# A change to a kernel

A Trainium2 kernel in raw Bass. Each change is traced through the code before it is run; then its result is given, and at the end why.

## The inputs

The reference program's inputs, by name, type and shape:

~~~text
L0_attn_x: float32 [1, 4096, 256]
L0_attn_w_in_local: float32 [768, 256]
L0_attn_b_in_local: float32 [768]
L0_attn_w_out_local: float32 [256, 256]
L0_attn_b_out_local: float32 [256]
L0_attn_w_in_global: float32 [768, 256]
L0_attn_b_in_global: float32 [768]
L0_attn_w_out_global: float32 [256, 256]
L0_attn_b_out_global: float32 [256]
L0_ffn_gate_weight: float32 [32, 256]
L0_ffn_e_score_correction_bias: float32 [32]
L0_ffn_experts_gate_up: float32 [32, 256, 256]
L0_ffn_experts_down: float32 [32, 256, 128]
L0_ffn_shared_gate_w: float32 [256, 256]
L0_ffn_shared_up_w: float32 [256, 256]
L0_ffn_shared_down_w: float32 [256, 256]
~~~

## The kernel

This version passes the check below. Parts that the changes do not touch are left out, as marked.

~~~python
from contextlib import ExitStack
import numpy as np
import concourse.bass as bass
from concourse import mybir
F32 = mybir.dt.float32
I32 = mybir.dt.int32
U32 = mybir.dt.uint32
ALU = mybir.AluOpType
ACT = mybir.ActivationFunctionType
X_AXIS = mybir.AxisListType.X
P = 128
D = 256
KC = D // P
T = 4096
NT = T // P
E = 32
I = 128
# ... lines 18 to 33 left out
NB = 224
MAGIC = 0x5F3759DF
FILLER, CHOSEN = -3.0e38, 3.0e38
def positive(eng, sem, value):
    if isinstance(value, int) and value <= 0:
        return
    eng.wait_ge(sem, value)
def by_pairs(eng, n, body):
    body(0, 0)
    body(1, 1)
    with eng.Fori(1, n // 2) as pair:
        body(pair * 2, 0)
        body(pair * 2 + 1, 1)
# ... lines 47 to 52 left out
def pairs_by_two(eng, body, last):
    body(0, 0)
    body(1, 1)
    with eng.Fori(1, NT // 4 - 1) as g:
# ... lines 57 to 73 left out
def build(nc, x_in, gate_t, gate_bias, wgu_in, wdn_in, wsg_in, wsu_in, wsd_in,
          wi_l, bi_l, wo_l, bo_l, wi_g, bi_g, wo_g, bo_g, out):
    ctx = ExitStack()
    with ctx:
        def sb(name, shape, dt=F32):
            return ctx.enter_context(nc.sbuf_tensor(name, shape, dt))
# ... lines 80 to 84 left out
        wgu = sb("wgu", [P, KC, E * 2 * I])
        wdn = sb("wdn", [P, E * D])
# ... lines 87 to 97 left out
        ident = sb("ident", [P, P])
        ones = sb("ones", [P, P])
        before = sb("before", [P, P])
# ... lines 101 to 106 left out
        iota_blk = sb("iota_blk", [P, 2])
        tok6 = sb("tok6", [P, NT])
        magic = sb("magic", [P, 1])
        padt = sb("padt", [P, ROW])
        xres = sb("xres", [P, NT, D])
        mv = sb("mv", [P, NT, 2])
        rstd = sb("rstd", [P, NT])
        newt = sb("newt", [P, 3, NT])
        stats = sb("stats", [P, 6])
        mv4 = sb("mv4", [P, 4, 2])
        stats4 = sb("stats4", [P, 4, 6])
        rstd4 = sb("rstd4", [P, 4])
        xnt = sb("xnt", [P, 2, D])
        ex = sb("ex", [P, 2, E])
        sc = sb("sc", [P, 2, E])
        sfc = sb("sfc", [P, 2, E])
        gmax = sb("gmax", [P, 2, NG + 8 - TOPG])
        msk = sb("msk", [P, 2, E + 8 - TOPK])
        gtop = sb("gtop", [P, 2, 8])
        grep = sb("grep", [P, 2, NG + 8 - TOPG])
        t8 = sb("t8", [P, 2, 8])
        mrep = sb("mrep", [P, 2, E + 8 - TOPK])
        slotm = sb("slotm", [P, 2, E])
        nth = sb("nth", [P, 2, E])
        sel = sb("sel", [P, 3, E])
        cw = sb("cw", [P, 2, E])
        csum = sb("csum", [P, 3, 2])
        slot = sb("slot", [P, 2, E])
        base = sb("base", [P, E])
        idx = sb("idx", [P, 4, 8], I32)
        tbl = sb("tbl", [P, 6, E])
        tcol = sb("tcol", [P, 12])
        etab = sb("etab", [P, 2 * P])
        itab = sb("itab", [1, 4 * P], I32)
        blk = sb("blk", [P, 4, ROW])
        rows = blk
# ... lines 143 to 149 stand in the diff
        dcol = sb("dcol", [P, 4])
        didx = sb("didx", [P, 4], I32)
        ans = sb("ans", [P, 2, TOPK * D])
        PARTS = ((0, 4), (4, TOPK))
        red = sb("red", [P, D])
        two_sums = [yb[:, 2 * j:2 * j + 2, :] for j in range(2)]
        third_sum = [red[:], sg[:].rearrange("p j i -> p (j i)")]
        xn = yb
        xs = blk
        ssg = sb("ssg", [P, 2, SI])
        hsh = sb("hsh", [P, 2, SI])
        diag = ssg[:].rearrange("p j (a b) -> p (j a) b", a=2)
        flat = ans[:].rearrange("p j n -> p (j n)")
# ... lines 163 to 168 stand in the diff
            v = flat[:, at[0]:at[0] + n]
            at[0] += n
            if len(shape) == 2:
                v = v.rearrange("p (a b) -> p a b", a=shape[0])
            return v
        xn2 = sb("xn2", [P, D])[:]
        kt = sb("kt", [P, 2, 2 * P])[:]
        qt = [t[:].rearrange("p j s -> p (j s)").rearrange("p (m n) -> p m n", m=2) for t in (hsh, ssg)]
        ssub = share(HL, SEG)
        pt = share(HL, SEG)
        ot = share(D)
        xn2t = [xbt[:], share(2, D)]
        def rows_t(n):
            return xn2t[n // 2 % 2][:, n % 2, :]
        own_at = TOPK * D * 2 - 4 * P
        assert at[0] <= own_at
        seg_t = flat[:, own_at:own_at + P]
        seg_v = flat[:, own_at + P:own_at + 3 * P]
        seg_ot = flat[:, own_at + 3 * P:own_at + 4 * P]
        seg_qk = yb[:, 0, :].rearrange("p (m s) -> p m s", m=4)
        seg_sub = yb[:, 1:3, :].rearrange("p a (h s) -> p (a h) s", h=HG)
        seg_pt = yb[:, 3, :].rearrange("p (h s) -> p h s", h=HG)
        seg_max = sb("seg_max", [NSEG, HG])
        seg_den = sb("seg_den", [NSEG, HG])
        seg_rden = sb("seg_rden", [NSEG, HG])
        vv = sb("vv", [P, 2, D])
        smax = sb("smax", [P, HL])
        nmax = sb("nmax", [P, HL])
        psum_ = sb("psum_", [P, HL])
        prob = sb("prob", [P, HL, SEG])
        rden = sb("rden", [P, HL])
        selt = sb("selt", [NSEG, P])
        glob = sb("glob", [NSEG, D])
        late = [sb(f"late{t}", [NSEG, P]) for t in range(2)]
        sums_of = [(ans[:, 0, 0:4 * D], ans[:, 0, 4 * D:]), (ans[:, 1, 0:4 * D], ans[:, 1, 4 * D:]),
                   (yb[:].rearrange("p k d -> p (k d)"), vv[:].rearrange("p k d -> p (k d)"))]
        bvb = hsh[:].rearrange("p j s -> p (j s)")[:, 0:2 * KC * NSEG].rearrange("p (k s) -> p k s", k=2 * KC)
        ps = ctx.enter_context(nc.psum_tensor("ps", [P, 8, 512], F32))
# ... lines 207 to 210 left out
        ld_exp = sem("ld_exp")
        padded = sem("padded")
        consts = sem("consts")
        vstep = sem("vector_step")
        vpassed = sem("vector_passed")
        ppassed = sem("pool_passed")
        pstep = sem("pool_step")
        block = ctx.enter_context(nc.Block())
        class RouteSems:
            def __init__(self, n):
                s = lambda name: sem(f"{name}_{n}")
                self.xn = s("rt_xn")
                self.xt = s("rt_xt")
                self.xts = s("rt_xts")
                self.store = [s("rt_store0"), s("rt_store1")]
                self.lg = s("rt_lg")
                self.ex = s("rt_ex")
                self.sel = s("rt_sel")
                self.rk = s("rt_rk")
                self.rkr = s("rt_rkr")
                self.rx = s("rt_rx")
                self.slots = s("rt_slots")
                self.take = s("rt_take")
                self.scat = [s(f"rt_scat{q}") for q in range(4)]
                if n == 0:
                    self.sh_gu = s("sh_gu")
                    self.sh_sg = s("sh_sg")
                    self.sh_h = s("sh_h")
                    self.sh_d = s("sh_d")
                    self.sh_x = s("sh_x")
        class ExpertSems:
            def __init__(self, n):
                self.n = n
                s = lambda name: sem(f"{name}_{n}")
                self.cnt = s("tb_diag")
                self.bc = s("tb_bc")
                self.tab = s("tb_tab")
                self.ld = [s(f"ex_ld{q}") for q in range(4)]
# ... lines 249 to 259 stand in the diff
                self.scat = [s(f"ex_scat{q}") for q in range(4)]
        class CombineSems:
            def __init__(self, n):
                s = lambda name: sem(f"{name}_{n}")
                self.ans = [[s(f"cb_ans{part}_{j}") for j in range(2)] for part in range(2)]
                self.xs = [s(f"cb_xs{q}") for q in range(4)]
                self.gu = s("cb_gu")
                self.sg = s("cb_sg")
                self.h = s("cb_h")
                self.d = s("cb_d")
                self.red = s("cb_red")
                self.part = s("cb_part")
                self.sum = s("cb_sum")
                self.out = s("cb_out")
        class SumSems:
            def __init__(self):
                s = lambda name: sem(f"{name}_0")
                self.ans = [[s(f"cs_ans{part}_{j}") for j in range(3)] for part in range(2)]
                self.four = s("cs_four")
                self.pair = s("cs_pair")
                self.own = s("cs_own")
                self.sum = s("cs_sum")
        R = [RouteSems(n) for n in range(2)]
        X = [ExpertSems(n) for n in range(2)]
        C0, C1 = SumSems(), CombineSems(1)
        m_w = sem("mean_weights")
        row_b = sem("row_biases")
        row_v = sem("row_vector")
        row_p = sem("row_tensor")
        g_v = sem("glob_vector")
        g_p = sem("glob_tensor")
        g_a = sem("glob_scalar")
        late_s = sem("late_select")
        late_p = sem("late_product")
        a_xn = sem("at_xn")
        a_passed = sem("at_passed")
        a_xt = sem("at_xt")
# ... lines 297 to 338 left out
        def load_experts(sp, p):
# ... lines 340 to 342 left out
            for k in range(2):
                sp.dma_start(rows_dram[bass.ds(p * (2 * CAP) + k * CAP, P), :], padt[:]).then_inc(padded, 16)
            sp.dma_start(wdn[:, bass.ds(p * (2 * D), 2 * D)], wdn_in[:, bass.ds(p * (2 * D), 2 * D)]
                         ).then_inc(ld_exp, 16)
            for c in range(KC):
                part = bass.ds(p * (4 * I), 4 * I)
                sp.dma_start(wgu[:, c, part], wgu_in[c][:, part]).then_inc(ld_exp, 16)
        def sp_route(sp, s, more=None):
            def store(i, j):
                sp.wait_ge(s.xts, i + 1)
                sp.dma_start(xnt_dram[bass.ds(i, 1)].rearrange("a p d -> (a p) d"),
                             xnt[:, j, :]).then_inc(s.store[j], 16)
            def pair(p):
# ... lines 356 to 360 left out
            pair(0)
            with sp.Fori(1, NT // 2) as p:
                pair(p)
        def sp_experts(sp, r, s):
            sp.wait_ge(s.tab, 1)
# ... lines 366 to 369 left out
            def body(g, peeled):
                for q in range(4):
                    n = g * 4 + q
                    first = sp.value_load(itab[0:1, bass.ds(n + 2 * P, 1)], min_val=0, max_val=E * CAP - P)
                    if not peeled:
                        sp.wait_ge(s.tx, n - 3)
                        sp.wait_ge(s.pick, n * 2 - 6)
                    sp.dma_start(blk[:, q, :], rows_dram[bass.ds(first, P), :]).then_inc(s.ld[q], 16)
            body(0, True)
            with sp.Fori(1, NB // 4) as g:
                body(g, False)
        def sp_sum(sp, x, s):
            ans_v = answers_dram.rearrange("(n p k) d -> n p (k d)", p=P, k=TOPK)
            for q in range(4):
                sp.wait_ge(x.scat[q], 16 * (NB // 4))
# ... lines 385 to 390 left out
        def sp_combine(sp, x, s, r):
# ... lines 392 to 394 left out
            def load_tokens(i, q):
                sp.dma_start(xs[:, q, 0:D], xnt_dram[bass.ds(i, 1)].rearrange("a p d -> (a p) d")
                             ).then_inc(s.xs[q], 16)
            def load_answers(i, j):
                for k, (a, b) in enumerate(PARTS):
                    positive(sp, s.red, i * 2 - 3 + k)
                    part = slice(a * D, b * D)
                    sp.dma_start(ans[:, j, part], ans_v[bass.ds(i, 1)][:, :, part].rearrange("a p d -> (a p) d")
                                 ).then_inc(s.ans[k][j], 16)
            sp.wait_ge(x.tx, NB)
            sp.wait_ge(x.pick, 2 * NB)
            for q in range(4):
                load_tokens(q, q)
            for q in range(4):
                sp.wait_ge(x.scat[q], 16 * (NB // 4))
            for q in range(2):
                load_answers(q, q % 2)
            with sp.Fori(0, NT // 4 - 1) as g:
                for q in range(4):
                    i = g * 4 + (q + 4)
                    sp.wait_ge(s.gu, i - 3)
# ... lines 416 to 419 left out
        def make_consts(pool):
# ... lines 421 to 429 left out
            pool.affine_select(out=ident[:], in_=ones[:], compare_op=ALU.is_equal, fill=0.0, base=0,
# ... lines 431 to 446 left out
        def pool_route_fours(pool, s):
            def pair(p, q0):
# ... lines 449 to 451 left out
                for m in range(2 * TOPK):
# ... lines 453 to 459 left out
                    pool.indirect_dma_start(
                        out=rows_dram, out_offset=bass.IndirectOffsetOnAxis(ap=idx[:, q, k:k + 1], axis=0),
                        in_=rows[:, q, :], in_offset=None).then_inc(s.scat[q], 16)
            pairs_by_two(pool, lambda p, k: pair(p, 2 * k), NT // 2)
        def pool_route_paced(pool, s):
            def step_of(i, k):
                return ((a_s, i + 1), (a_o, i), (a_qk, i + 3), (a_out, i), (a_v, i + 2), (a_pt, i + 1))[k]
            def pair(p, q0):
# ... lines 468 to 470 left out
                for t in range(2):
                    i = p * 2 + (6 + t)
                    for k in range(TOPK):
# ... lines 474 to 479 left out
                        pool.indirect_dma_start(
                            out=rows_dram, out_offset=bass.IndirectOffsetOnAxis(ap=idx[:, q, k:k + 1], axis=0),
                            in_=rows[:, q, :], in_offset=None).then_inc(s.scat[q], 16)
            with pool.Fori(0, 6) as g:
                pair(g * 2, 0)
                pair(g * 2 + 1, 2)
            for p in range(12, NT // 2):
                pair(p, 2 * (p % 2))
        def pool_experts(pool, s):
            with pool.Fori(0, NB // 4) as g:
                for q in range(4):
                    pool.wait_ge(s.y, g * 4 + (q + 1))
                    pool.sem_inc(s.take, 1)
                    pool.indirect_dma_start(
                        out=answers_dram, out_offset=bass.IndirectOffsetOnAxis(ap=didx[:, q:q + 1], axis=0),
                        in_=yb[:, q, :], in_offset=None, bounds_check=T * TOPK - 1,
                        oob_is_err=False).then_inc(s.scat[q], 16)
        def pool_sum(pool, s):
            for i in range(NT):
                two = sums_of[i % 3][1]
                pool.wait_ge(s.ans[1][i % 3], 16 * (i // 3 + 1))
                pool.tensor_tensor(two[:, 0:D], two[:, 0:D], two[:, D:], ALU.add).then_inc(s.pair, 1)
# ... lines 502 to 516 left out
        def mm(out_, lhs, rhs, start=True, stop=True):
            return nc.tensor.matmul(out_, lhs, rhs, start=start, stop=stop)
        def pe_route_t(pe, s, i, q, bank=RT):
# ... lines 520 to 522 left out
            for c in range(KC):
                m = pe.transpose(ps[:, bank, c * P:(c + 1) * P], xn[:, q, c * P:(c + 1) * P], ident[:])
            m.then_inc(s.xt, 1)
        def pe_route_lg(pe, s, i, q):
            pe.wait_ge(s.xts, i + 1)
            j = q % 2
            for c in range(KC):
                m = mm(ps[:, RT, LG0 + j * E:LG0 + (j + 1) * E], xnt[:, j, c * P:(c + 1) * P], wgate[:, c, :],
# ... lines 531 to 533 left out
        def pe_route_rk(pe, s, p, bank):
            pe.wait_ge(s.sel, p + 1)
            rk = lambda k, n: ps[:, bank, RK0 + k * E:RK0 + (k + n) * E]
            mm(rk(0, 3), before[:], sel[:], stop=False)
            mm(rk(1, 2), ones[:], sel[:, 0:1, :].to_broadcast([P, 2, E]), start=False, stop=False)
            mm(rk(2, 1), ones[:], sel[:, 1, :], start=False).then_inc(s.rk, 1)
        SHARED_GU, SHARED_DN = 0, 2
        FIRST_RT = SHARED_DN + 1
        def pe_shared_gu(pe, s, i, j):
            positive(pe, s.sh_h, i - 1)
            for k in range(4):
                for c in range(KC):
                    m = mm(ps[:, SHARED_GU + j, k * P:(k + 1) * P], wsgu[:, c, k * P:(k + 1) * P],
                           xnt[:, j, c * P:(c + 1) * P], start=(c == 0), stop=(c == KC - 1))
            m.then_inc(s.sh_gu, 1)
        def pe_shared_dn(pe, s, i, j):
            pe.wait_ge(s.sh_h, i + 1)
            positive(pe, s.sh_x, i - 1)
            for c in range(SI // P):
                m = mm(ps[:, SHARED_DN + j, 0:D], hsh[:, j, c * P:(c + 1) * P], wsd[:, c, :],
# ... lines 554 to 560 left out
                            positive(pe, s.ex, p)
                        pe_route_t(pe, s, p * 2 + t, 2 * k + t)
                        pe_route_lg(pe, s, p * 2 + t, 2 * k + t)
            def gate_up(p):
                if pair_exists(p):
                    for t in range(2):
                        pe_shared_gu(pe, s, p * 2 + t, t)
            def body(p, k):
                if isinstance(p, int) and p == 0:
                    pe_route_rk(pe, s, p, VO)
                    pe_shared_gu(pe, s, 1, 1)
                    transposed(1, 1 - k)
                    for t in range(2):
                        pe_shared_dn(pe, s, t, t)
                    gate_up(1)
                    pe.wait_ge(s.rkr, 1)
                    pe_route_rk(pe, s, 1, VO)
                    return
                transposed(p + 1, 1 - k)
                if not (isinstance(p, int) and p == 1):
                    pe.wait_ge(s.rkr, p)
                    pe_route_rk(pe, s, p, VO)
                for t in range(2):
                    pe_shared_dn(pe, s, p * 2 + t, t)
                gate_up(p + 1)
            pe_route_t(pe, s, 0, 0)
            pe_route_t(pe, s, 1, 1, FIRST_RT)
            pe_route_lg(pe, s, 0, 0)
            pe_route_lg(pe, s, 1, 1)
            pe.wait_ge(ld_shared, N_SHARED)
            pe_shared_gu(pe, s, 0, 0)
            pairs_by_two(pe, body, NT // 2)
        def pe_table(pe, s):
            pe.wait_ge(s.cnt, 1)
            for k in range(4):
                m = mm(ps[:, 0, k * P:(k + 1) * P], ones[:], diag[:, k, :])
# ... lines 597 to 612 stand in the diff
                    m = pe.transpose(ps[:, TX + q % 2, c * P:(c + 1) * P], blk[:, q, c * P:(c + 1) * P], ident[:])
                m.then_inc(s.tx, 1)
# ... lines 615 to 641 stand in the diff
        def pe_experts_run(pe, s):
            step = pe_experts(pe, s)
            for n in range(4):
                step(n, n % 4, m=0)
            with pe.Fori(1, NB // 4 - 1) as g:
                for q in range(4):
                    step(g * 4 + q, q)
            for n in range(NB - 4, NB + 2):
                step(n, n % 4, m=0)
        def pe_combine(pe, s):
            def gate_up(i, q):
                pe.wait_ge(s.xs[q], 16 * (i // 4 + 1) if isinstance(i, int) else i * 4 + (16 - 4 * q))
                for k in range(4):
                    for c in range(KC):
                        m = mm(ps[:, q % 2, k * P:(k + 1) * P], wsgu[:, c, k * P:(k + 1) * P],
                               xs[:, q, c * P:(c + 1) * P], start=(c == 0), stop=(c == KC - 1))
                m.then_inc(s.gu, 1)
            def down(i, q):
                j = q % 2
                pe.wait_ge(s.h, i + 1)
                positive(pe, s.sum, i - 3)
                for c in range(SI // P):
                    m = mm(ps[:, 2 + q, 0:D], hsh[:, j, c * P:(c + 1) * P], wsd[:, c, :],
                           start=(c == 0), stop=(c == SI // P - 1))
                m.then_inc(s.d, 1)
            gate_up(0, 0)
            for i in range(3):
                gate_up(i + 1, i + 1)
                down(i, i)
            with pe.Fori(1, NT // 4) as g:
                for q in range(4):
                    gate_up(g * 4 + q, q)
                    down(g * 4 + (q - 1), (q + 3) % 4)
            down(NT - 1, 3)
        def pe_sum(pe, s):
            def body(i, q):
# ... lines 678 to 681 left out
                for k in range(4):
                    m = mm(ps[:, q, 0:D], ident[:], four[:, k * D:(k + 1) * D], start=(k == 0), stop=(k == 3))
                m.then_inc(s.four, 1)
            def mean(i):
                pe.wait_ge(m_w, i // 4 + 1)
                for c in range(KC):
                    m = mm(ps[:, MEANS, c * NSEG + 2 * i:c * NSEG + 2 * i + 2], xres[:, i, c * P:(c + 1) * P],
# ... lines 689 to 707 left out
            def last_means():
                pe.wait_ge(m_w, NT // 4)
                pe.wait_ge(a_xts, 4)
                mm(ps[:, EARLY, 0:NSEG], ones[:], minus_mean[:].rearrange("p n g -> p (n g)")).then_inc(g_p, 1)
# ... lines 712 to 718 left out
        def pe_row(pe):
            pe.wait_ge(row_v, 1)
            for c in range(KC):
                mm(ps[0:NSEG, GL, 0:D], bvb[:, c, :], wol[:, c, :], start=(c == 0), stop=False)
                m = mm(ps[0:NSEG, GL, 0:D], bvb[:, KC + c, :], wog[:, c, :], start=False, stop=(c == KC - 1))
            m.then_inc(row_p, 1)
        def pe_seg_qkv(pe):
            xg = lambda c: seg_t[:, c * NSEG:(c + 1) * NSEG]
            pe.wait_ge(g_v, 1)
            for m_ in range(4):
                for c in range(KC):
                    m = mm(ps[:, GL, m_ * NSEG:(m_ + 1) * NSEG], wig[:, c, m_ * P:(m_ + 1) * P], xg(c),
                           start=(c == 0), stop=(c == KC - 1))
            for c in range(KC):
                m = mm(ps[0:NSEG, GL, D:2 * D], xg(c), wig[:, c, 2 * D:3 * D], start=(c == 0), stop=(c == KC - 1))
            m.then_inc(g_p, 1)
        def pe_seg_scores(pe):
            pe.wait_ge(g_v, 3)
            pe.wait_ge(a_ex, 2)
            for h in range(HG):
                r, c = HDG * (h % 2), h // 2
                m = mm(ps[0:NSEG, GS0 + h % 2, GAT + c * NSEG:GAT + (c + 1) * NSEG], seg_qk[r:r + HDG, c, :],
                       seg_qk[r:r + HDG, 2 + c, :])
            m.then_inc(g_p, 1)
        def pe_seg_prob(pe):
            pe.wait_ge(g_a, 1)
            for h in range(HG):
                m = pe.transpose(ps[0:NSEG, GL, h * NSEG:(h + 1) * NSEG], seg_sub[0:NSEG, h, :],
                                 ident[0:NSEG, 0:NSEG])
            m.then_inc(g_p, 1)
        def pe_seg_mix(pe):
            pe.wait_ge(g_v, 5)
            for h in range(HG):
                m = mm(ps[0:NSEG, GL, D + h * HDG:D + (h + 1) * HDG], seg_pt[0:NSEG, h, :],
                       seg_v[0:NSEG, h * HDG:(h + 1) * HDG])
            m.then_inc(g_p, 1)
        def pe_seg_turn(pe):
            pe.wait_ge(g_v, 6)
            for c in range(KC):
                m = pe.transpose(ps[:, GL, c * NSEG:(c + 1) * NSEG], red[0:NSEG, c * P:(c + 1) * P],
                                 ident[0:NSEG, 0:NSEG])
            m.then_inc(g_p, 1)
        def pe_seg_out(pe):
            pe.wait_ge(g_v, 7)
            for c in range(KC):
                m = mm(ps[0:NSEG, GL, D:2 * D], seg_ot[:, c * NSEG:(c + 1) * NSEG], wog[:, c, :],
                       start=(c == 0), stop=(c == KC - 1))
            m.then_inc(g_p, 1)
        def pe_late(pe):
            pe.wait_ge(g_v, 8)
            pe.wait_ge(late_s, 2)
            for t in range(2):
                m = mm(ps[:, GL, t * D:(t + 1) * D], late[t][:], glob[:])
            m.then_inc(late_p, 1)
        def pe_qk(pe, n, half, done, k, bank=QK):
            pe.wait_ge(a_xts, n)
            positive(pe, a_pts, done)
            for m_ in range(2):
                q = 2 * half + m_
                for c in range(KC):
                    m = mm(ps[:, bank, m_ * 2 * P:(m_ + 1) * 2 * P].rearrange("p (t q) -> p t q", t=2),
# ... lines 780 to 782 left out
        def pe_v(pe, i, n):
            positive(pe, a_vs, i)
            for g in range(2):
                for c in range(KC):
                    for half in range(2):
                        m = mm(ps[half * SEG:(half + 1) * SEG, VO, V0 + g * P:V0 + (g + 1) * P],
                               rows_t(n)[:, c * P + g * SEG:c * P + (g + 1) * SEG],
                               wil[:, c, 2 * D + half * P:2 * D + (half + 1) * P],
                               start=(c == 0), stop=(c == KC - 1))
            m.then_inc(a_v, 1)
        def pe_t2(pe, i, bank=T2, at_=AFTER_S):
# ... lines 794 to 796 left out
            for c in range(KC):
                m = pe.transpose(ps[:, bank, at_ + c * P:at_ + (c + 1) * P], xn2[:, c * P:(c + 1) * P], ident[:])
            m.then_inc(a_xt, 1)
        def pe_out(pe, i):
# ... lines 801 to 803 left out
            for c in range(KC):
                m = mm(ps[:, OUT, D:2 * D], ot[:, c * P:(c + 1) * P], wol[:, c, :],
# ... lines 806 to 809 left out
            else:
                if isinstance(i, int) and i == 2:
                    pe.wait_ge(g_v, 8)
                mm(ps[:, OUT, D:2 * D], selt[:], glob[:], start=False, stop=True).then_inc(a_out, 1)
        def pe_mix(pe, i, j):
# ... lines 815 to 817 left out
            for g in range(2):
                for r in range(4):
                    for half, bank in enumerate((HD, VO)):
                        keys, at_ = slice(half * SEG, (half + 1) * SEG), g * P + r * HDL
                        m = mm(ps[HDL * r:HDL * (r + 1), bank, g * SEG:(g + 1) * SEG],
                               vv[keys, j, at_:at_ + HDL], pt[keys, g * 4 + r, :])
            m.then_inc(a_o, 1)
        def pe_attend(pe, i, j, k, between):
# ... lines 826 to 836 left out
            for c in range(2):
                for g in range(2):
                    for r in range(4):
                        a, b = HDL * r, SEG * g
                        keys = slice(j * P + b, j * P + b + SEG)
                        m = mm(ps[b:b + SEG, r, c * SEG:(c + 1) * SEG], qt[k][a:a + HDL, c, keys],
# ... lines 843 to 863 left out
            for r in range(4):
                for g in range(2):
                    seg = slice(g * SEG, (g + 1) * SEG)
                    m = pe.transpose(ps[:, QK + g, r * SEG:(r + 1) * SEG],
                                     prob[seg, 2 * r:2 * r + 2, :].rearrange("p h k -> p (h k)"), ident[seg, seg])
# ... lines 869 to 918 left out
        def act_route_xt(act, s, i, q, bank=RT):
            j = q % 2
            act.wait_ge(s.xt, i + 1)
            if s is R[0]:
# ... lines 923 to 925 left out
            act.copy(xnt[:, j, :], ps[:, bank, 0:D]).then_inc(s.xts, 1)
        def act_route_ex(act, s, p):
            act.wait_ge(s.lg, p + 1)
            positive(act, s.sel, p)
            act.activation(ex[:], ps[:, RT, LG0:LG0 + 2 * E].rearrange("p (t e) -> p t e", t=2),
                           ACT.Exp, scale=-1.0).then_inc(s.ex, 1)
        def act_route_rows(act, s, p, k):
            for q in (2 * k, 2 * k + 1):
                positive(act, s.scat[q], visits(p, k, 2, 16 * TOPK))
            act.wait_ge(s.xn, p * 2 + 2)
            act.copy(rows[:, 2 * k:2 * k + 2, 0:D], xn[:, 2 * k:2 * k + 2, :]).then_inc(s.rx, 1)
        def act_route(act, s):
            def transposed(p, k):
                if pair_exists(p):
                    for t in range(2):
                        act_route_xt(act, s, p * 2 + t, 2 * k + t)
                    act_route_ex(act, s, p)
            def shared(p):
                for t in range(2):
                    act.wait_ge(s.sh_gu, p * 2 + t + 1)
                    positive(act, s.sh_h, p * 2 + t - 1)
                    act.activation(ssg[:, t, :], ps[:, SHARED_GU + t, 0:SI], ACT.Silu).then_inc(s.sh_sg, 1)
            def body(p, k):
                if isinstance(p, int) and p == 0:
                    act_route_rows(act, s, p, k)
                    shared(p)
                    transposed(p + 1, 1 - k)
                else:
                    shared(p)
                    transposed(p + 1, 1 - k)
                    act_route_rows(act, s, p, k)
            act_route_xt(act, s, 0, 0)
            act_route_xt(act, s, 1, 1, FIRST_RT)
            act_route_ex(act, s, 0)
            pairs_by_two(act, body, NT // 2)
        def act_experts(act, s):
            def xt_copy(n, j):
# ... lines 963 to 981 stand in the diff
            step(3, 1, m=0)
# ... lines 983 to 989 stand in the diff
                act.wait_ge(s.gu, i + 1)
                positive(act, s.h, i - 1)
                act.activation(ssg[:, j, :], ps[:, j, 0:SI], ACT.Silu).then_inc(s.sg, 1)
            by_pairs(act, NT, body)
        def act_exp_table(act, x):
            act.wait_ge(x.h, NB)
            act.activation(sg[:, 0, 0:1], ones[:, 0:1], ACT.Exp)
        def act_late(act):
            for t in range(2):
                act.copy(late[t][:].rearrange("s (g t) -> s g t", g=2),
                         ident[0:NSEG, 2 * t:2 * t + 2].unsqueeze(2).to_broadcast([NSEG, 2, SEG])
                         ).then_inc(late_s, 1)
        def act_seg_exp(act):
            act.wait_ge(g_v, 4)
            act.activation(seg_sub[0:NSEG, 0:HG, :], seg_sub[0:NSEG, HG:2 * HG, :], ACT.Exp,
                           scale=float(HDG) ** -0.5).then_inc(g_a, 1)
        def act_v(act, i, j):
            act.wait_ge(a_v, i + 1)
            positive(act, a_o, i - 1)
            act.copy(vv[:, j, :], ps[:, VO, V0:V0 + D]).then_inc(a_vs, 1)
        def act_qk(act, p, half, k, bank=QK):
            act.wait_ge(a_qk, p * 2 + 1 + half)
            positive(act, a_s, p * 2 - 2 + 2 * half)
            dst = kt if half else qt[k]
            for m_ in range(2):
                b = 2 * half + m_
                a = act.activation(dst[:, m_, :], ps[:, bank, m_ * 2 * P:(m_ + 1) * 2 * P], ACT.Identity,
                                   bias=bil[:, b:b + 1])
            a.then_inc(a_qks, 1)
        def act_heads(act, i):
            act.wait_ge(a_o, i + 1)
            positive(act, a_out, i)
            act.copy(ot.rearrange("p (c q) -> p c q", c=KC), ps[:, HD:VO + 1, 0:P]).then_inc(a_ots, 1)
            act.copy(selt[:].rearrange("s (g t) -> s g t", g=2),
                     ident[0:NSEG, bass.ds(i * 2, 2)].unsqueeze(2).to_broadcast([NSEG, 2, SEG])
                     ).then_inc(a_sel, 1)
        def act_xt(act, i, n, bank=T2, at_=AFTER_S):
            act.wait_ge(a_xt, i + 1)
            positive(act, a_v, i - 3)
            act.copy(rows_t(n), ps[:, bank, at_:at_ + D]).then_inc(a_xts, 1)
        def act_prob(act, i):
            act.wait_ge(a_pt, i + 1)
            positive(act, a_o, i)
            act.copy(pt.rearrange("p (g r) q -> p g (r q)", g=2), ps[:, QK:QK + 2, 0:4 * SEG]).then_inc(a_pts, 1)
# ... lines 1034 to 1095 left out
        def inverse_root(st, var, y, a, b, steps=3):
# ... lines 1097 to 1099 left out
            st.then(v.tensor_scalar(y.bitcast(I32), b.bitcast(I32), -1.0, float(MAGIC), ALU.mult, ALU.add))
# ... lines 1101 to 1103 left out
        def newton(st, y, a, b, steps):
            v = nc.vector
            for _ in range(steps):
                st.then(v.tensor_tensor(b, y, y, ALU.mult))
                st.then(v.scalar_tensor_tensor(out=b, in0=b, scalar=-0.5, in1=a, op0=ALU.mult, op1=ALU.mult))
                st.then(v.scalar_tensor_tensor(out=y, in0=b, scalar=1.5, in1=y, op0=ALU.add, op1=ALU.mult))
        def xtile(i):
            return xres[:, bass.ds(i, 1), :].rearrange("p a d -> p (a d)")
        def mean_of(i):
            return mv[:, bass.ds(i, 1), 0:1].rearrange("p a b -> p (a b)")
# ... lines 1114 to 1125 left out
        def v_norm(v, s, p, k, at):
            positive(v, s.xt, p * 2 - 2)
            positive(v, s.rx, p - 1)
            for t in range(2):
                v.tensor_scalar(xn[:, 2 * k + t, :], xtile(p * 2 + t), mv4[:, at + t, 0:1],
                                rstd4[:, at + t:at + t + 1], ALU.subtract, ALU.mult).then_inc(s.xn, 1)
        def v_route_groups(v, st, s, p):
# ... lines 1133 to 1148 left out
            for t in range(2):
                st.did(v.scalar_tensor_tensor(
                    out=msk[:, t, 0:E].rearrange("p (g e) -> p g e", g=NG),
                    in0=grep[:, t, 0:NG].unsqueeze(2).to_broadcast([P, NG, GS]), scalar=CHOSEN,
                    in1=sfc[:, t, :].rearrange("p (g e) -> p g e", g=NG), op0=ALU.is_equal, op1=ALU.mult))
# ... lines 1154 to 1171 left out
        def v_route_weights(v, st, s, p, k):
            two = slice(2 * k, 2 * k + 2)
            v.wait_ge(s.sel, p + 1)
            st.did(v.tensor_tensor(cw[:], sc[:], sel[:, 0:2, :], ALU.mult))
            for t in range(2):
                st.did(v.tensor_tensor_scan(nth[:, t, :], ones[:, 0:E], sel[:, t, :], 0.0, ALU.mult, ALU.add))
# ... lines 1178 to 1181 left out
            for t in range(2):
                st.did(v.tensor_scalar(rows[:, 2 * k + t, COL_DEST:ROW], nth[:, t, :],
                                       tok6[:, bass.ds(p * 2 + t, 1)], None, ALU.add))
# ... lines 1185 to 1187 left out
            st.did(v.scalar_tensor_tensor(out=rows[:, two, COL_W:COL_W + E], in0=cw[:], scalar=SCALE * HALF,
                                          in1=csum[:, 2, :].unsqueeze(2).to_broadcast([P, 2, E]),
                                          op0=ALU.mult, op1=ALU.mult))
        def v_route_slots(v, st, s, p, k):
            v.wait_ge(s.rkr, p + 1)
            st.then(v.tensor_tensor(slotm[:], sel[:, 0:2, :], slot[:], ALU.mult))
# ... lines 1194 to 1197 left out
        def v_pairs(v, st, body, last, steps, rest=2):
# ... lines 1199 to 1202 left out
            with v.Fori(1, groups) as g:
# ... lines 1204 to 1211 left out
        def v_route(v, st, s):
# ... lines 1213 to 1216 left out
            def hidden(p):
                for t in range(2):
                    v.wait_ge(s.sh_sg, p * 2 + t + 1)
                    positive(v, s.sh_d, p * 2 + t - 1)
                    v.tensor_tensor(hsh[:, t, :], ssg[:, t, :], ps[:, SHARED_GU + t, SI:2 * SI],
                                    ALU.mult).then_inc(s.sh_h, 1)
            def add_shared(p):
                for t in range(2):
                    v.wait_ge(s.sh_d, p * 2 + t + 1)
                    v.scalar_tensor_tensor(out=xtile(p * 2 + t), in0=ps[:, SHARED_DN + t, 0:D], scalar=HALF,
                                           in1=xtile(p * 2 + t), op0=ALU.mult, op1=ALU.add).then_inc(s.sh_x, 1)
# ... lines 1228 to 1268 left out
        def v_table(v, st, r, s):
# ... lines 1270 to 1272 left out
                                    iota_thr[:].unsqueeze(1).to_broadcast([P, E, E]), ALU.is_gt))
            st.then(v.tensor_reduce(nb, cmp_[:], X_AXIS, ALU.add))
            st.then(v.tensor_tensor_scan(cum, ones[:, 0:E], nb, 0.0, ALU.mult, ALU.add))
            for h in range(2):
                ge, start = tbl[:, 3, :], tbl[:, 4, :]
                ecol, scol, fcol = (tcol[:, 3 * h + k:3 * h + k + 1] for k in range(3))
                lcol = tcol[:, 8 + h:9 + h]
                st.then(v.tensor_scalar(ge, cum, iota_blk[:, h:h + 1], None, ALU.is_le))
                st.did(v.tensor_reduce(ecol, ge, X_AXIS, ALU.add))
                st.then(v.tensor_tensor(start, ge, cum, ALU.mult))
                st.then(v.tensor_reduce(scol, start, X_AXIS, ALU.max))
                st.then(v.tensor_tensor(fcol, iota_blk[:, h:h + 1], scol, ALU.subtract))
                st.then(v.tensor_scalar(fcol, fcol, float(P), None, ALU.mult))
                st.then(v.tensor_scalar(tcol[:, 6 + h:7 + h], ecol, float(CAP), None, ALU.mult))
                st.then(v.tensor_tensor(fcol, fcol, tcol[:, 6 + h:7 + h], ALU.add))
                st.then(v.scalar_tensor_tensor(out=start, in0=iota_e[:], scalar=ecol, in1=base[:],
                                               op0=ALU.is_equal, op1=ALU.mult, accum_out=lcol))
                st.then(v.tensor_scalar(lcol, lcol, -2.0 * P, None, ALU.add))
                st.did(v.tensor_tensor(tcol[:, 10 + h:11 + h], fcol, lcol, ALU.subtract))
                st.then(v.tensor_tensor(fcol, fcol, lcol, ALU.min))
                st.then(v.tensor_scalar(fcol, fcol, float(P), None, ALU.add))
                st.then(v.tensor_scalar(fcol, fcol, 0.0, None, ALU.max))
                st.then(v.tensor_scalar(ecol, ecol, float(E - 1), None, ALU.min))
                st.did(v.tensor_scalar(diag[:, h, :], ident[:], ecol, None, ALU.mult))
                st.did(v.tensor_scalar(diag[:, 2 + h, :], ident[:], fcol, None, ALU.mult))
                st.then(v.tensor_scalar(diag_twice[:, h, :], ident[:], tcol[:, 10 + h:11 + h], None, ALU.mult))
            v.sem_inc(s.cnt, 1)
            v.wait_ge(s.bc, 1)
            st.did(v.tensor_copy(etab[:], ps[:, 0, 0:2 * P]))
            st.did(v.tensor_scalar(skip, ps[:, 1, 0:2 * P], iota_blk[:, 0:1], float(NOWHERE),
                                   ALU.is_gt, ALU.mult))
            st.then(v.tensor_copy(itab[:], ps[0:1, 0, :]))
            v.sem_inc(s.tab, 1)
        def v_experts(v, st, s):
            start = st.base + st.n
            st.rebase(start)
# ... lines 1309 to 1315 stand in the diff
                        in1=blk[:, q, col:col + E], op0=ALU.is_equal, op1=ALU.mult,
                        accum_out=out_[:, q:q + 1]).then_inc(s.pick, 1)
            def step(n, q, m=None):
# ... lines 1319 to 1336 stand in the diff
            pick(0, 0)
            pick(1, 1)
            for n in range(4):
                step(n, n % 4, m=0)
            one = 1
            with v.Fori(1, NB // 4 - 1) as g:
                for q in range(4):
                    st.rebase(g * (4 * one) + (start + q - 2))
                    step(g * 4 + q, q)
            st.rebase(start + NB - 4 - 2)
            for n in range(NB - 4, NB + 2):
                step(n, n % 4, m=0)
        def v_sum(v, st, s):
            def own(i):
                v.wait_ge(s.pair, i + 1)
                v.tensor_tensor(xtile(i), sums_of[i % 3][1][:, 0:D], xtile(i), ALU.add).then_inc(s.own, 1)
            def stats_of(i):
                v.wait_ge(s.sum, i + 1)
                st.sync()
                v.sem_inc(vpassed, 1)
                st.did(v.bn_stats(stats[:], xtile(i)))
            def finish_stats(q):
                st.sync()
                v.sem_inc(vpassed, 1)
                st.did(v.bn_aggr(mv4[:, q, :], stats[:]))
            def roots(g, turn):
                a, b = newt[:, 0, 0:4], newt[:, 1, 0:4]
                if turn == 0:
                    st.sync()
                    st.did(v.tensor_copy(mv[:, bass.ds(g * 4, 4), :], mv4[:]))
                    seed(st, mv4[:, :, 1], rstd4[:], a, b)
                else:
                    newton(st, rstd4[:], a, b, 1)
                    if turn == 3:
                        four = slice(g * 4, g * 4 + 4)
                        st.did(v.tensor_copy(rstd[:, four], rstd4[:]))
                        st.then(v.tensor_tensor(share_rstd[:, four, :],
                                                share_of[:].unsqueeze(1).to_broadcast([P, 4, 2]),
                                                rstd4[:].unsqueeze(2).to_broadcast([P, 4, 2]), ALU.mult))
                        v.scalar_tensor_tensor(out=minus_mean[:, four, :], in0=share_rstd[:, four, :], scalar=-1.0,
                                               in1=mv[:, four, 0:1].to_broadcast([P, 4, 2]),
                                               op0=ALU.mult, op1=ALU.mult).then_inc(m_w, 1)
# ... lines 1379 to 1382 left out
            def body(g, q):
# ... lines 1384 to 1395 left out
                elif i == NT:
# ... lines 1397 to 1424 left out
        def v_combine(v, st, s):
            def hidden(i, j):
                v.wait_ge(s.sg, i + 1)
                positive(v, s.d, i - 1)
                v.tensor_tensor(hsh[:, j, :], ssg[:, j, :], ps[:, j, SI:2 * SI], ALU.mult).then_inc(s.h, 1)
            def final(i, q):
                v.wait_ge(s.part, i * 3 + 3)
                v.wait_ge(s.d, i + 1)
                v.scalar_tensor_tensor(out=xtile(i), in0=ps[:, 2 + q, 0:D], scalar=HALF, in1=xtile(i),
                                       op0=ALU.mult, op1=ALU.add).then_inc(s.sum, 1)
# ... lines 1435 to 1450 left out
            with v.Fori(1, NT // 4 - 1) as g:
# ... lines 1452 to 1481 left out
        def v_seg_mix(v):
            v.wait_ge(g_p, 6)
            v.tensor_tensor(red[0:NSEG, :].rearrange("p (h d) -> p h d", h=HG),
                            ps[0:NSEG, GL, D:2 * D].rearrange("p (h d) -> p h d", h=HG),
                            seg_rden[:].unsqueeze(2).to_broadcast([NSEG, HG, HDG]), ALU.mult).then_inc(g_v, 1)
# ... lines 1487 to 1497 left out
        def v_xn2(v, i):
            positive(v, a_xt, i)
            v.tensor_scalar(xn2, xtile(i), mean_of(i), rstd[:, bass.ds(i, 1)],
                            ALU.subtract, ALU.mult).then_inc(a_xn, 1)
# ... lines 1502 to 1504 left out
        def v_attend(v, st, i, between):
# ... lines 1506 to 1512 left out
            v.tensor_scalar(nmax[:], smax[:], -float(HDL) ** -0.5, None, ALU.mult).then_inc(a_max, 1)
# ... lines 1514 to 1520 left out
            v.tensor_tensor(prob[:], ssub, rden[:].unsqueeze(2).to_broadcast([P, HL, SEG]),
                            ALU.mult).then_inc(a_pr, 1)
# ... lines 1523 to 1585 left out
        def _(sp):
# ... lines 1587 to 1598 left out
        def _(pool):
# ... lines 1600 to 1607 left out
        def _(pe):
# ... lines 1609 to 1621 left out
        def _(act):
            act.wait_ge(consts, N_CONST)
            act.activation(sg[:, 0, 0:1], ones[:, 0:1], ACT.Exp)
# ... lines 1625 to 1638 left out
        def _(v):
# ... lines 1640 to 1649 left out
def kernel(L0_attn_x, L0_attn_w_in_local, L0_attn_b_in_local, L0_attn_w_out_local, L0_attn_b_out_local,
# ... lines 1651 to 1656 left out
    arrays = {
# ... lines 1658 to 1660 left out
        "in_gate_up": c(np.asarray(L0_ffn_experts_gate_up).transpose(2, 0, 1)).reshape(KC, P, E * 2 * I),
        "in_down": c(np.asarray(L0_ffn_experts_down).transpose(2, 0, 1)).reshape(I, E * D),
# ... lines 1663 to 1680 left out
~~~

## The check

Each version is built for the chip and then run in the instruction-level simulator with its race detector on. The run must end, and the outputs must be finite and agree with the reference within bounds. A version can fail by a data race, a semaphore race, a deadlock, NaN or inf, wrong values, a read of memory that it has not written, or a refusal by the build. The simulator fills memory that was never written with NaN and refuses most reads of bytes that still belong to an earlier tile.

## Change 1, to the kernel above

~~~diff
--- before.py
+++ after.py
@@ -143,7 +143,6 @@
         xbt = sb("xbt", [P, 2, D])
         sg = sb("sg", [P, 2, I])
         hb = sb("hb", [P, 2, I])
-        hbt = sb("hbt", [P, 2, I])
         yb = sb("yb", [P, 4, D])
         picked = sb("picked", [P, 2, E])
         wcol = sb("wcol", [P, 4])
@@ -163,6 +162,8 @@
         cmp_ = flat[:, 0:E * E].rearrange("p (e j) -> p e j", e=E)
         diag_twice = flat[:, E * E:E * E + 2 * P].rearrange("p (h b) -> p h b", h=2)
         skip = flat[:, E * E + 2 * P:E * E + 4 * P]
+        staged = flat[:, E * E + 4 * P:E * E + 4 * P + 2 * KC * 2 * I].rearrange(
+            "p (j c i) -> p j c i", j=2, c=KC)
         at = [0]
         def share(*shape):
             n = int(np.prod(shape))
@@ -249,11 +250,10 @@
                 self.tx = s("ex_tx")
                 self.xt = s("ex_xt")
                 self.pick = s("ex_pick")
+                self.staged = s("ex_staged")
                 self.gu = s("ex_gu")
                 self.sg = s("ex_sg")
                 self.h = s("ex_h")
-                self.ht = s("ex_ht")
-                self.hts = s("ex_hts")
                 self.d = s("ex_d")
                 self.y = s("ex_y")
                 self.take = s("ex_take")
@@ -597,16 +597,11 @@
             for h in range(2):
                 m = mm(ps[:, 1, h * P:(h + 1) * P], ones[:], diag_twice[:, h, :])
             m.then_inc(s.bc, 1)
-        TX, GU, HT, DN = 0, 2, 4, 6
+        TX, GU, DN = 0, 2, 6
         def pe_experts(pe, s):
-            now = [pe.alloc_register(f"expert_now{j}_{s.n}") for j in range(2)]
-            old = [pe.alloc_register(f"expert_old{j}_{s.n}") for j in range(2)]
+            expert = [pe.alloc_register(f"expert{j}_{s.n}") for j in range(2)]
             pe.wait_ge(s.tab, 1)
             pe.wait_ge(ld_exp, 16 * 3 * (NT // 2))
-            pe.reg_load(now[0], itab[0:1, 0:1])
-            pe.reg_mov(now[1], 0)
-            pe.reg_mov(old[0], 0)
-            pe.reg_mov(old[1], 0)
             def tx(n, q):
                 pe.wait_ge(s.ld[q], 16 * (n // 4 + 1) if isinstance(n, int) else n * 4 + (16 - 4 * q))
                 for c in range(KC):
@@ -615,27 +610,23 @@
             def step(n, q, m=None):
                 j = q % 2
                 if m is None or n < NB:
-                    e = pe.snap(now[j], min_val=0, max_val=E - 1)
+                    pe.wait_ge(s.staged, n + 1)
                     pe.wait_ge(s.xt, n + 1)
-                    for c in range(KC):
-                        g = mm(ps[:, GU + j, 0:2 * I], xbt[:, j, c * P:(c + 1) * P],
-                               wgu[:, c, bass.ds(e * (2 * I), 2 * I)], start=(c == 0), stop=(c == KC - 1))
+                    for half in range(2):
+                        for c in range(KC):
+                            g = mm(ps[:, GU + j, half * P:(half + 1) * P],
+                                   staged[:, j, c, half * I:(half + 1) * I],
+                                   xbt[:, j, c * P:(c + 1) * P], start=(c == 0), stop=(c == KC - 1))
                     g.then_inc(s.gu, 1)
-                if m is None or n + 1 < NB:
-                    pe.reg_mov(old[1 - j], now[1 - j])
-                    pe.reg_load(now[1 - j], itab[0:1, bass.ds(n + 1, 1)])
-                elif n + 1 == NB:
-                    pe.reg_mov(old[1 - j], now[1 - j])
                 if m is None or n >= 2:
-                    e2 = pe.snap(old[j], min_val=0, max_val=E - 1)
-                    pe.wait_ge(s.hts, n - 1)
+                    e = pe.snap(expert[j], min_val=0, max_val=E - 1)
+                    pe.wait_ge(s.h, n - 1)
                     positive(pe, s.y, n - 3)
-                    mm(ps[:, DN + j, 0:D], hbt[:, j, :], wdn[:, bass.ds(e2 * D, D)]).then_inc(s.d, 1)
-                if m is None or 1 <= n < NB + 1:
-                    pe.wait_ge(s.h, n)
-                    pe.transpose(ps[:, HT + 1 - j, 0:P], hb[:, 1 - j, :], ident[:]).then_inc(s.ht, 1)
+                    mm(ps[:, DN + j, 0:D], hb[:, j, :], wdn[:, bass.ds(e * D, D)]).then_inc(s.d, 1)
                 if m is None or n + 2 < NB:
                     tx(n + 2, (q + 2) % 4)
+                if m is None or 1 <= n < NB + 1:
+                    pe.reg_load(expert[1 - j], itab[0:1, bass.ds(n - 1, 1)])
             tx(0, 0)
             tx(1, 1)
             return step
@@ -963,19 +954,29 @@
                 act.wait_ge(s.tx, n + 1)
                 positive(act, s.gu, n - 1)
                 act.copy(xbt[:, j, :], ps[:, TX + j, 0:D]).then_inc(s.xt, 1)
+            expert = [act.alloc_register(f"staged_expert{j}_{s.n}") for j in range(2)]
+            def stage(n, j):
+                e = act.snap(expert[j], min_val=0, max_val=E - 1)
+                positive(act, s.gu, n - 1)
+                act.copy(staged[:, j, :, :], wgu[:, :, bass.ds(e * (2 * I), 2 * I)]).then_inc(s.staged, 1)
             def step(n, j, m=None):
-                if m is None or n < NB:
-                    act.wait_ge(s.gu, n + 1)
-                    positive(act, s.h, n - 1)
-                    act.activation(sg[:, j, :], ps[:, GU + j, 0:I], ACT.Silu).then_inc(s.sg, 1)
-                if m is None or n >= 1:
-                    act.wait_ge(s.ht, n)
-                    positive(act, s.d, n - 2)
-                    act.copy(hbt[:, 1 - j, :], ps[:, HT + 1 - j, 0:P]).then_inc(s.hts, 1)
+                act.wait_ge(s.gu, n + 1)
+                positive(act, s.h, n - 1)
+                act.activation(sg[:, j, :], ps[:, GU + j, 0:P], ACT.Silu).then_inc(s.sg, 1)
                 if m is None or n + 2 < NB:
                     xt_copy(n + 2, j)
+                    stage(n + 2, j)
+                if m is None or n + 3 < NB:
+                    act.reg_load(expert[1 - j], itab[0:1, bass.ds(n + 3, 1)])
+            act.wait_ge(s.tab, 1)
+            act.wait_ge(ld_exp, 16 * 3 * (NT // 2))
+            for j in range(2):
+                act.reg_load(expert[j], itab[0:1, j:j + 1])
             xt_copy(0, 0)
+            stage(0, 0)
             xt_copy(1, 1)
+            stage(1, 1)
+            act.reg_load(expert[0], itab[0:1, 2:3])
             step(0, 0, m=0)
             step(1, 1, m=0)
             step(2, 0, m=0)
@@ -983,7 +984,7 @@
             with act.Fori(2, NB // 2 - 1) as pair:
                 step(pair * 2, 0)
                 step(pair * 2 + 1, 1)
-            for n in range(NB - 2, NB + 1):
+            for n in range(NB - 2, NB):
                 step(n, n % 2, m=0)
         def act_combine(act, s):
             def body(i, j):
@@ -1309,7 +1310,7 @@
             def pick(n, q):
                 v.wait_ge(s.ld[q], 16 * (n // 4 + 1) if isinstance(n, int) else n * 4 + (16 - 4 * q))
                 positive(v, s.pick, n * 2)
-                positive(v, s.h, n - 3)
+                positive(v, s.y, n - 3)
                 for k, (col, out_) in enumerate(((COL_W, wcol), (COL_DEST, dcol))):
                     v.scalar_tensor_tensor(
                         out=picked[:, k, :], in0=iota_e[:], scalar=etab[:, bass.ds(n, 1)],
@@ -1319,18 +1320,16 @@
                 j = q % 2
                 if m is None or n < NB:
                     v.wait_ge(s.sg, n + 1)
-                    positive(v, s.ht, n - 1)
-                    v.wait_ge(s.pick, n * 2 + 2)
-                    v.scalar_tensor_tensor(out=hb[:, j, :], in0=ps[:, GU + j, I:2 * I],
-                                           scalar=wcol[:, q:q + 1], in1=sg[:, j, :],
-                                           op0=ALU.mult, op1=ALU.mult).then_inc(s.h, 1)
+                    positive(v, s.d, n - 1)
+                    v.tensor_tensor(hb[:, j, :], ps[:, GU + j, P:2 * P], sg[:, j, :], ALU.mult).then_inc(s.h, 1)
                 if m is None or n >= 2:
                     k = (q + 2) % 4
                     positive(v, s.scat[k],
                              16 * ((n - 2) // 4) if isinstance(n, int) else n * 4 - (8 + 4 * k))
                     st.did(v.tensor_tensor(didx[:, k:k + 1], dcol[:, k:k + 1], skip[:, bass.ds(n - 2, 1)], ALU.add))
                     v.wait_ge(s.d, n - 1)
-                    v.tensor_copy(yb[:, k, :], ps[:, DN + j, 0:D]).then_inc(s.y, 1)
+                    v.wait_ge(s.pick, n * 2 - 2)
+                    v.tensor_scalar(yb[:, k, :], ps[:, DN + j, 0:D], wcol[:, k:k + 1], None, ALU.mult).then_inc(s.y, 1)
                     st.sync()
                 if m is None or n + 2 < NB:
                     pick(n + 2, (q + 2) % 4)
~~~

### Trace

1. The hunks, in order.
   - `hbt` is dropped (`[P, 2, I]`, 1 KiB per partition).
   - `staged` becomes a view of `flat`, columns `E*E + 4*P` to `+ 2*KC*2*I`, that is 1536 to 2560.
   - `ExpertSems` gains `staged` and loses `ht` and `hts`.
   - `pe_experts`: banks HT 4 and 5 are unused; gate/up is computed transposed from `staged`; down reads `hb`; there is one register pair `expert`.
   - `act_experts`: `stage` copies one expert's slice of `wgu`, the `hbt` copy is gone, and the tail ends at NB-1.
   - `v_experts`: `pick` waits `s.y` in place of `s.h`, `hb` is a plain product, and `wcol` is applied at `yb`.

2. Space and aliasing of `staged`. `flat` has 2·TOPK·D columns. `step_of` has six entries indexed by k in `range(TOPK)`, and `two[:, D:]` adds to D columns, so TOPK = 6 and `flat` has 3072. `skip` ends at 1536, so `cmp_`, `diag_twice` and `skip` do not meet `staged`. `seg_t` begins at `own_at` = 3072 - 512 = 2560, just past its end. The attention views do overlap it, but ACT first waits `s.tab`, which Vector raises after `s.bc`, which PE raises in program order after its earlier work. Answer loads wait for all of `x.scat`, in the printed waits. The region is clear.

3. Operands of the new matmuls. `staged[:, j, c, half*I:(half+1)*I]` is [d, i], stationary, and `xbt[:, j, c*P:(c+1)*P]` is [d, token], moving. The output is [i, token]: gate in columns 0:128, up in 128:256 of bank GU+j. The half-0 accumulation is finished before half 1's start clears the bank's bits, so that is harmless. `hb` is [i, token], so `hb` against `wdn` [i, D] gives [token, D]. `wcol` is per token and multiplies there. The mathematics holds.

4. Are the experts' indices right?
   - ACT: registers hold blocks 0 and 1, `stage(0)` and `stage(1)` use them, then `expert[0]` takes `itab` 2. Step 0 stages block 2 and loads 3 into `expert[1]`; step 1 stages 3. In a middle trip, step 100 stages 102 and loads 103. Step 221 stages 223 and loads `itab` entry 224, inside the 512 entries and unused.
   - PE: step 1 loads `itab` 0 into `expert[0]`, used by step 2 for block 0. Step 224 loads entry 223, used by step 225 for block 223. Both closed.
   - ACT's wait on `ld_exp` is 16·3·16 = 768, matching three DMAs for each of 16 pairs.

5. `pick` and `dcol`. `pick(n+2)` in step n waits `s.y` >= n-1, the count reached by block n-2's `yb` in that same step, so no self-deadlock; it protects `wcol[(n+2)%4]`. The `didx` add now precedes the `s.pick` wait. For block n-2 < 223, `pick(n)` in step n-2 had already waited 2n, which covers it. For block 223 in step 225, the pick of step 221 is older than h(222), and step 224 waited `s.d` >= 223, which needed h(222). The Trainium skill describes VectorE's queue as strict FIFO, and `st.sync` calls lie in between, so this looks ordered; it is not the main risk.

6. Buffers across engines.
   - `xbt` and `staged`: block n+2's copies wait `s.gu` >= n+1, so block n's matmuls are done.
   - `hb[j]` at Vector step n waits `s.d` >= n-1, so block n-2's down matmul is done.
   - DN bank: PE waits `s.y` >= n-3, so block n-4 has been read.
   - `sg[j]`: ACT waits `s.h` >= n-1, so block n-2 has been consumed.
   
   All close.

7. The GU bank. Readers of block n-2 in bank GU+j are ACT's Silu on columns 0:P and Vector's `v.tensor_tensor(hb[:, j, :], ps[:, GU + j, P:2 * P], sg[:, j, :], ALU.mult)`. Does PE step n wait for the second before it rewrites that bank? The removed code had `pe.wait_ge(s.h, n)` before the transpose. In PE step n-1 that meant `s.h` >= n-1, so h(n-2) was finished before step n's gate/up matmuls. That wait left with the transpose.

8. What replaces it. In PE step n, `pe.wait_ge(s.h, n - 1)` stands after the gate/up matmuls, before the down matmul. In step n-1 the same line asks only `s.h` >= n-2, that is block n-3. The waits in front of the write are `s.staged` >= n+1 and `s.xt` >= n+1. ACT raises both for block n in its step n-2, where it waits `s.gu` >= n-1 and `s.h` >= n-3 (block n-4), runs Silu(n-2), then copies. So they order PE behind Silu(n-2) but not behind h(n-2).

9. First trip by hand. PE step 0 fills bank 2 with block 0. ACT step 0 waits `s.gu` >= 1, runs Silu to raise `s.sg` to 1, then runs `xt_copy(2)` and `stage(2)`. Vector step 0, after `s.sg` >= 1, reads bank 2 columns 128:256. PE step 1 has n < 2, so no `s.h` wait. PE step 2 waits `s.staged` >= 3 and `s.xt` >= 3, then writes bank 2 with block 2. Nothing in that chain includes `s.h` >= 1.

10. Other indirect routes. PE's `tx` waits only `s.ld[q]`; SP's load of block n+1 waits `s.tx` >= n-2 and `s.pick` >= 2n-4, that is `pick(n-3)`, issued in Vector step n-5, older than h(n-2). PE's `s.y` >= n-4 in step n-1 concerns block n-5. None covers h(n-2). In a middle trip, PE step 100 writes bank 2 with only `s.h` >= 98 (blocks up to 97) behind it, while h(98) may still read it. The last case, step 223 against h(221), is the same.

11. Consequence in timing. ACT's copies of 256 and 512 columns follow Silu, so in a usual run Vector probably finishes first and values may be right; but that is pace, not order. The Trainium skill says a TensorE write against a VectorE read on one bank and quadrant collides, and that semaphores must guard it by bank.

12. Deadlock check. PE step n needs `staged`/`xt` of n from ACT step n-2 and h(n-2) from Vector step n-2. Vector step n needs sg(n) and d(n-2), which PE issues in step n without needing h(n). No cycle appears.

13. Weighing. Indices, aliasing, shapes and liveness hold. The one fault found is the unguarded rewrite of GU+j against Vector's read of block n-2, met from PE step 2 of the first expert pass and present on every schedule as an unordered pair. The forecast is a data race on PSUM.

Verdict before the run: it fails with a data race (chance of passing: 4 in 100).

### Result

The version failed with a data race.

~~~text
PsumBankConflict: PSUM bank conflict (core 0): PE WRITE(ps) and the earlier DVE READ(ps) both use PSUM bank 2, partitions 0-31, and nothing orders them: the earlier instruction is DVE instruction #813 and engine PE is only synchronized with DVE instructions through #808.
Prior Instruction I-5987 : DVE TensorTensor wait:S[ex_sg_0]>=1 out=[dt.float32@hb_set:[[256, 128], [1, 128]]] in=[dt.float32@ps_set+1152:[[4096, 128], [1, 128]], dt.float32@sg_set:[[256, 128], [1, 128]]] op=AluOpType.mult  update:S[ex_h_0]++1
Current Instruction I-1999 :  PE Matmult wait:S[ex_xt_0]>=3 out=[dt.float32@ps_set+1024:[[4096, 128], [1, 128]]] in=[dt.float32@xbt_set:[[512, 128], [1, 128]], dt.float32@ans_set+1536:[[3072, 128], [1, 128]]] start_tensor_calc=True stop_tensor_calc=False tile_size=(128, 128) tile_position=(0, 0) 
~~~

## Trying a fix

Steps 7 to 9 found this: `I-1999` is PE's block-2 gate/up write to bank 2 after `s.xt` >= 3; `I-5987` is Vector's block-0 read there (DVE #813; PE synchronized through #808). The repair tried here supplies `s.h` >= n - 1 before that write.

~~~diff
--- before.py
+++ after.py
@@ -611,4 +611,5 @@
                 j = q % 2
                 if m is None or n < NB:
+                    positive(pe, s.h, n - 1)
                     pe.wait_ge(s.staged, n + 1)
                     pe.wait_ge(s.xt, n + 1)
~~~

PE step n now waits for h of block n-2 before writing bank GU+j, so both banks are covered, in peeled steps and loop alike. Vector step n-2 needs Silu of n-2 and down of n-4, both fed by earlier PE steps, so no cycle closes. Increments of `s.h` stay in Vector order. A fault hidden behind the first stop, such as aliasing of `staged` in the second pass, remains the main risk. Chance of passing: 85 in 100.

The patched version passed the check.

The run confirms that the added `s.h` wait orders the GU bank's rewrite behind Vector's read, and that no second fault appears in the check; the patched version was not run on a chip. The patch cures the fault. It removes the overlap of block n's gate/up with Vector's product of block n-2, which one bank does not allow. ACT's `stage`, with the same wait, is another place, which no run tested.

## Why change 1 failed

Before the change, the line `pe.wait_ge(s.h, n)`, which in step n-1 asked `s.h` >= n-1, ordered step n's bank rewrite behind Vector's read of block n-2; it was deleted along with the transpose.

The deciding rule is in the Trainium skill's "PSUM — Partial Sum Buffer": guard by bank × quadrant, disjoint columns included. On overlap it gives `PSUM_COLLISION` and mostly wrong reads; a late read would also lose its up half.

The trace in hindsight. Steps 7 to 9 decided it, naming the lost `s.h` wait and the exact first pair. The result confirms step 11's distinction between pace and order, since the pair is reported as unordered.

Step 5 is false in "For block n-2 < 223, `pick(n)` in step n-2 had already waited 2n": for block 222, n is 224 and no `pick(224)` runs. `pick(223)` in step 221 waits 446, which covers block 222.

The definition of TOPK stands in left-out lines, so step 2 inferred 6 from printed uses; the message's row of 3072 = 2·6·256 supports it.

To carry over. When a change deletes a step together with its semaphore wait, recheck every later access that the wait ordered, in PSUM against each other engine's reads and writes of the same bank and quadrant, and count how many blocks back the remaining waits reach before that access.
